# A change to a kernel

A Trainium2 kernel in raw Bass. Each change is traced through the code before it is run; then its result is given, and at the end why.

## The inputs

From the reference program:

~~~python
kernel_name = 'mk_macaron_d1_jaxref_r8_b98d78'
_drawn_inputs = setup_inputs
def setup_inputs(seed: int=0):
    np.random.seed(seed)
    _w = jnp.asarray
    def _L0_attn_setup():
        import jax, jax.numpy as jnp
        import numpy as np
        B, N, D = (2, 256, 128)
        H = 16
        HD = D // H
        NEG = -1e+30
        key = jax.random.key(seed)
        ks = jax.random.split(key, 6)
        s = 0.02
        return {'x': jax.random.normal(ks[0], (B, N, D), dtype=jnp.float32), 'Wq': jax.random.normal(ks[1], (D, D), dtype=jnp.float32) * s, 'Wk': jax.random.normal(ks[2], (D, D), dtype=jnp.float32) * s, 'Wv': jax.random.normal(ks[3], (D, D), dtype=jnp.float32) * s, 'Wo': jax.random.normal(ks[4], (D, D), dtype=jnp.float32) * s, 'Wf': jax.random.normal(ks[5], (D, H), dtype=jnp.float32) * s}
    _L0_attn_in = _L0_attn_setup()
    def _L0_ffn_setup():
        import jax, jax.numpy as jnp
        import numpy as np
        TOP_K = 2
        key = jax.random.key(seed)
        k1, k2, k3 = jax.random.split(key, 3)
        B, S, H, E = (4, 256, 128, 8)
        hidden_states = jax.random.normal(k1, (B, S, H), dtype=jnp.float32)
        Wg = jax.random.normal(k2, (H, E), dtype=jnp.float32) * H ** (-0.5)
        We = jax.random.normal(k3, (E, H, H), dtype=jnp.float32) * H ** (-0.5)
        be = jnp.zeros((E, H), dtype=jnp.float32)
        return {'hidden_states': hidden_states, 'Wg': Wg, 'We': We, 'be': be}
    _L0_ffn_in = _L0_ffn_setup()
    _d = {'L0_attn_x': _L0_attn_in['x'], 'L0_attn_Wq': _L0_attn_in['Wq'], 'L0_attn_Wk': _L0_attn_in['Wk'], 'L0_attn_Wv': _L0_attn_in['Wv'], 'L0_attn_Wo': _L0_attn_in['Wo'], 'L0_attn_Wf': _L0_attn_in['Wf'], 'L0_ffn_Wg': _L0_ffn_in['Wg'], 'L0_ffn_We': _L0_ffn_in['We'], 'L0_ffn_be': _L0_ffn_in['be']}
    _x0 = _d['L0_attn_x']
    _d['L0_attn_x'] = jax.random.normal(jax.random.fold_in(jax.random.key(seed), 1), (16, 256, 128), dtype=_x0.dtype)
    del _x0
    return _d
def setup_inputs(seed=0):
    import zlib
    import numpy as np
    out = dict(_drawn_inputs(seed))
    spreads = {'L0_ffn_be': (0.0, 0.1)}
    factors = {'L0_attn_Wq': 8.0, 'L0_attn_Wk': 8.0, 'L0_attn_Wf': 7.049}
    for name, (base, spread) in spreads.items():
        noise = np.random.default_rng([zlib.crc32(name.encode()), seed]).standard_normal(out[name].shape)
        drawn = base * np.exp(spread * noise) if base else spread * noise
        out[name] = jnp.asarray(drawn.astype(out[name].dtype))
    for name, factor in factors.items():
        out[name] = (out[name] * factor).astype(out[name].dtype)
    return out
~~~

## The kernel

This version passes the check below. Parts that the changes do not touch are left out, as marked.

~~~python
import concourse.bass as bass
from concourse import mybir
from contextlib import ExitStack
FP32 = mybir.dt.float32
FP32R = mybir.dt.float32r
BF16 = mybir.dt.bfloat16
U32 = mybir.dt.uint32
ALU = mybir.AluOpType
ACT = mybir.ActivationFunctionType
AX = mybir.AxisListType
P = 128
EPS = 1e-5
BANK = 512
def at_least(eng, sem, value):
    if isinstance(value, int) and value <= 0:
        return
    eng.wait_ge(sem, value)
def wait_apart(eng, sem, value, counted):
    eng.wait_ge(sem, value)
    eng.sem_inc(counted, 1)
def run_steps(eng, step, first, last, body, unroll, after=None):
    lo, hi = body
    for i in range(first, lo):
        step(i, i)
        if after is not None:
            after(i)
    with eng.Fori(0, (hi - lo) // unroll) as k:
        for part in range(unroll):
            step(k * unroll + (lo + part), lo + part)
    for i in range(hi, last):
        step(i, i)
def run_layers(eng, moe1, attention, moe2, groups, seqs, after=None):
    def moe_steps(part, first, last, after=None):
        run_steps(eng, lambda i, s: [part(i, s, k) for k in range(4)], first, last, (2, groups - 2), 2, after)
    def beside(order, i_attention, moe, i_moe):
        for at, which in enumerate(order):
            done = order[:at].count(which)
            if which == "a":
                attention(i_attention, i_attention, done)
            else:
                moe(i_moe, i_moe, done)
    moe_steps(moe1, -2, groups - 2, after)
    beside("amamammaaa", -2, moe1, groups - 2)
    beside("amamammaaa", -1, moe1, groups - 1)
    run_steps(eng, lambda i, s: [attention(i, s, k) for k in range(6)], 0, seqs - 1, (2, 2 + (seqs - 5) // 3 * 3), 3)
    beside("amaamamaam", seqs - 1, moe2, -2)
    beside("amaamamaam", seqs, moe2, -1)
    beside("aaaamamamm", seqs + 1, moe2, 0)
    moe_steps(moe2, 1, groups)
def constants(nc, ctx, w, c):
    sem = lambda name: ctx.enter_context(nc.semaphore(name))
    experts_in, small_in, bias_in = sem("experts_in"), sem("small_in"), sem("bias_in")
    filled, zeroed, split_hi, bias_hi = sem("filled"), sem("bias_zeroed"), sem("split_hi"), sem("bias_hi")
    pool_made, weights_split = sem("pool_made"), sem("weights_split")
    E, D = c["E"], P
    def load_weights(sp):
        sp.dma_start(c["we"][:, :, :], w["We"].rearrange("e h d -> h e d")).then_inc(experts_in, 16)
        sp.dma_start(c["wg"][:, :], w["Wg"]).then_inc(experts_in, 16)
    def load_rest(sp):
        sp.wait_ge(zeroed, 1)
        for part in range(3):
            for q in range(4):
# ... lines 63 to 69 left out
    def make(pool):
        nc.gpsimd.memset(c["minus_half"][:, :], -0.5).then_inc(pool_made, 1)
        nc.gpsimd.memset(c["ident"][:, :], 0.0).then_inc(filled, 1)
        nc.gpsimd.memset(c["bias"][:, :], 0.0).then_inc(zeroed, 1)
        pool.wait_ge(filled, 1)
        nc.gpsimd.affine_select(out=c["ident"][:, :], in_=c["ident"][:, :], compare_op=ALU.not_equal, fill=1.0,
                                base=0, pattern=[[-1, P]], channel_multiplier=1).then_inc(filled, 1)
        nc.gpsimd.iota(c["expert_no"][:, :], pattern=[[1, E]], base=0, channel_multiplier=0,
                       allow_small_or_imprecise_dtypes=True).then_inc(pool_made, 1)
        pool.wait_ge(pool_made, 2)
    def split_high(act):
        nc.scalar.preload_act_table_set("natural_log_exp_and_others")
        act.wait_ge(experts_in, 16 * 2)
        nc.scalar.activation(c["we_hi"][:, :], c["we"][:, :, :].rearrange("p e d -> p (e d)"), ACT.Copy).then_inc(split_hi, 1)
        nc.scalar.activation(c["wg_hi"][:, :], c["wg"][:, :], ACT.Copy).then_inc(split_hi, 1)
    def split_low(dve):
        dve.wait_ge(split_hi, 2)
        nc.vector.tensor_tensor(c["wg_lo"][:, :], c["wg"][:, :], c["wg_hi"][:, :].bitcast(FP32), ALU.subtract)
        nc.vector.tensor_tensor(c["we_lo"][:, :], c["we"][:, :, :].rearrange("p e d -> p (e d)"),
                                c["we_hi"][:, :].bitcast(FP32), ALU.subtract).then_inc(weights_split, 1)
        dve.wait_ge(pool_made, 2)
    def split_bias(dve):
        dve.wait_ge(bias_in, 16 * 12)
        nc.vector.tensor_copy(c["bias_split"][:, :], c["bias"][:, :]).then_inc(bias_hi, 1)
        dve.wait_ge(bias_hi, 1)
        nc.vector.tensor_tensor(c["bias_split"][64:96, :], c["bias"][64:96, :],
                                c["bias_split"][64:96, :].bitcast(FP32), ALU.subtract).then_inc(bias_hi, 1)
    return dict(load_weights=load_weights, load_rest=load_rest, make=make, split_high=split_high,
                split_low=split_low, split_bias=split_bias, filled=filled, small_in=small_in,
                weights_split=weights_split, bias_hi=bias_hi)
def moe_tiles(nc, ctx, E, Q, D):
    sb = lambda name, shape, dt: ctx.enter_context(nc.sbuf_tensor("m_" + name, shape, dt))
# ... lines 102 to 127 left out
def moe_layer(nc, ctx, c, made, tiles, banks, x_all, tag, x_dram=None, out_dram=None, before=None):
    E, Q, G = c["E"], 4, x_all.shape[1] // 4
    D = P
    sem = lambda name: ctx.enter_context(nc.semaphore(tag + name))
# ... lines 132 to 151 left out
    CH = 8
    def load_group(sp, g):
        at_least(sp, x_in, g * 16)
        sp.dma_start(x_all[:, bass.ds(g * Q, Q), :],
                     x_dram[bass.ds(g * (Q * P), Q * P), :].rearrange("(q p) d -> p q d", p=P)).then_inc(x_in, 16)
    def store(sp):
        with sp.Fori(0, G) as g:
            sp.wait_ge(upper_used, g * Q + Q)
            sp.dma_start(out_dram[bass.ds(g * (Q * P), Q * P), :].rearrange("(q p) d -> p q d", p=P),
                         x_all[:, bass.ds(g * Q, Q), :]).then_inc(stored, 16)
        sp.wait_ge(stored, 16 * G)
    def gpsimd(pool):
# ... lines 164 to 172 left out
        def rstd_of(n, b):
            pool.wait_ge(eps_done, n)
            nc.gpsimd.tensor_tensor(rstd[:, b], var_eps[:, b], c["minus_half"][:, 0:Q],
                                    ALU.pow).then_inc(rstd_done, 1)
            pool.wait_ge(rstd_done, n)
            nc.gpsimd.tensor_tensor(shift[:, b], neg_mean[:, b], rstd[:, b], ALU.mult).then_inc(shift_done, 1)
        def part(i, s, q):
            N, B, b, n = s + 2 < G, 0 <= s, s % 2, i + 3
            if B:
                add_upper(i, q)
            if q == 0 and N and not (x_dram is not None and s == -1):
                rstd_of(n, b)
            if q == 0 and x_dram is not None and s == -2:
                rstd_of(2, 1)
        return part
    def scalar(act):
        def experts(i, s, q):
            t = i * Q + q
            act.wait_ge(y_ready, t + 1)
            at_least(act, pair_done, t - 1)
            for j in range(4):
                last = nc.scalar.activation(scaled[:, q % 2, j], y_high[q % 2][:, j * D:(j + 1) * D], ACT.Copy,
                                            scale=gates[:, s % 2, q, 4 + j:5 + j])
            last.then_inc(high_used, 1)
        def exp_gap(i):
            act.wait_ge(chain, (i + 1) * CH + 2)
            nc.scalar.activation(egap[:, :], gap[:, :], ACT.Exp).then_inc(egap_ready, 1)
        def part(i, s, q):
            b, n = s % 2, i + 3
            N, A, B = s + 2 < G, -1 <= s and s + 1 < G, 0 <= s
            if q == 0 and B:
                act.wait_ge(gates_t_ready, i + 1)
                nc.scalar.activation(gates_t[:, :], gates_t_view, ACT.Copy).then_inc(gates_t_copied, 1)
            if q == 3 and N:
                act.wait_ge(xt_ready, n)
                nc.scalar.activation(xt_hi[:, b], xt_bank[:, :], ACT.Copy).then_inc(hi_ready, 1)
            if B:
                experts(i, s, q)
# ... lines 211 to 221 left out
    def vector(dve):
# ... lines 223 to 234 left out
        def finish(t, q):
            dve.wait_ge(upper_done, t + 1)
            dve.wait_ge(low_chain, t * 4 + 4)
            nc.vector.tensor_tensor(tile(t), lower[:, q % 2, 3], upper[:, q % 2], ALU.add).then_inc(upper_used, 1)
        def after_link(n, k):
            dve.wait_ge(chain, (n - 1) * CH + k)
# ... lines 241 to 253 left out
        def part(i, s, q):
            N, A, B = s + 2 < G, -1 <= s and s + 1 < G, 0 <= s
# ... lines 256 to 313 left out
            if q == 3 and A:
                after_link(n, 7)
                nc.vector.tensor_copy(gates3[:, 0:3:2], flat.unsqueeze(1).broadcast_to([P, 2, Q * E])).then_inc(chain, 1)
            if B:
                expert(i, s, q, 2)
# ... lines 319 to 331 left out
            if q == 2 and A:
                after_link(n, 5)
                nc.vector.tensor_tensor(hot[:, :, :, :], hot[:, :, :, :],
                                        g12[:, :, :].unsqueeze(3).broadcast_to([P, 2, Q, E]), ALU.mult).then_inc(chain, 1)
            if q == 3 and s == G - 1:
                finish(G * Q - 1, 1)
        return part
    def tensor(pe):
        def experts(i, s, q):
            t = i * Q + q
            b = s % 2
            at_least(pe, low_chain, (t - 1) * 4)
            at_least(pe, high_used, t - 1)
            hi, lo = xt_hi[:, b, q * P:(q + 1) * P], xt_lo[:, b, q * P:(q + 1) * P]
            H = 4 * D
            for k, (x_part, w_part) in enumerate(((hi, c["we_hi"]), (hi, c["we_lo"]), (lo, c["we_hi"]))):
                nc.tensor.matmul(y_low[q % 2][:, :], x_part, w_part[:, 0:H], start=k == 0, stop=k == 2)
                last = nc.tensor.matmul(y_high[q % 2][:, :], x_part, w_part[:, H:2 * H], start=k == 0, stop=k == 2)
            last.then_inc(y_ready, 1)
        def part(i, s, q):
            a, n = (s + 1) % 2, i + 2
            N, A, B = s + 2 < G, -1 <= s and s + 1 < G, 0 <= s
            if s == -1 and q == 0 and x_dram is not None:
                pe.wait_ge(made["weights_split"], 1)
            if s == -2 and q == 3 and x_dram is not None:
                pe.wait_ge(made["filled"], 2)
            if s == 0 and q == 0 and x_dram is None:
                pe.wait_ge(before["attn_done"], 4 * G - 1)
                pe.wait_ge(before["wt_exp"], 2 * G * 12)
            if B:
                experts(i, s, q)
            if q == 0 and B:
                pe.wait_ge(gates_ready, i + 1)
                nc.tensor.transpose(gates_t_view, gates3[:, :, :].rearrange("p k n -> p (k n)").bitcast(FP32),
                                    c["ident"][:, :]).then_inc(gates_t_ready, 1)
                pe.wait_ge(gates_t_copied, i + 1)
                if A:
                    pe.wait_ge(lo_ready, n)
                if s == 0 and x_dram is not None:
                    pe.wait_ge(made["bias_hi"], 2)
                nc.tensor.matmul(bias_bank[:, :], gates_t[:, :], c["bias_split"][:, :],
                                 start=True, stop=True).then_inc(bias_ready, 1)
            if q == 1 and A:
                pe.wait_ge(lo_ready, n)
                for k in range(Q):
                    hi, lo = xt_hi[:, a, k * P:(k + 1) * P], xt_lo[:, a, k * P:(k + 1) * P]
                    nc.tensor.matmul(logits[:, k], hi, c["wg_hi"][:, :], start=True, stop=False)
                    nc.tensor.matmul(logits[:, k], hi, c["wg_lo"][:, :], start=False, stop=False)
                    last = nc.tensor.matmul(logits[:, k], lo, c["wg_hi"][:, :], start=False, stop=True)
                last.then_inc(logits_ready, 1)
            if q == 3 and N:
                pe.wait_ge(xn_done, i + 3)
                if B:
                    pe.wait_ge(bias_added, i + 1)
                else:
                    at_least(pe, lo_ready, n)
                for k in range(Q):
                    last = nc.tensor.transpose(xt_bank[:, k * P:(k + 1) * P], xn[:, k], c["ident"][:, :])
                last.then_inc(xt_ready, 1)
        return part
    return dict(load_group=load_group, store=store, gpsimd=gpsimd, scalar=scalar, vector=vector, tensor=tensor,
                tiles_done=upper_used, high_used=high_used)
def attention_layer(nc, ctx, c, made, banks, x_all, S_LEN, before):
    H, D = c["H"], P
    NSEQ = x_all.shape[1] // 2
    HD = D // H
    NG, NU = 4, H // 4
    HW = 16
    ROWS = 3 * HD + 2
    KR = NG * ROWS
    KM = KR + 2
    KD = KM + 3
    SCALE = float(HD) ** -0.5
    N = S_LEN
    sb = lambda name, shape, dt: ctx.enter_context(nc.sbuf_tensor("a_" + name, shape, dt))
    sem = lambda name: ctx.enter_context(nc.semaphore("a_" + name))
# ... lines 408 to 418 left out
    neg_c = sb("neg_c", [H, N], FP32)
    c_parts = sb("c_parts", [H, 2, N], FP32R)
    wq_dgu = sb("wq_dgu", [P, D], FP32)
    wk_dgu = sb("wk_dgu", [P, D], FP32)
    ones_row = sb("ones_row", [H, N], FP32)
    zero_row = sb("zero_row", [P, N], FP32)
    ones_r = sb("ones_r", [2, NU * N], FP32R)
    q_parts = sb("q_parts", [P, 2, N], FP32R)
    k_parts = sb("k_parts", [P, 2, N], FP32R)
    q_rows = [sb(f"q_rows{b}", [KD, H, N], FP32R) for b in range(3)]
    k_rows = [sb(f"k_rows{b}", [KD, NU, N], FP32R) for b in range(3)]
    v_sb = [sb(f"v{b}", [P, 2 * H // 2, 3, HW], FP32) for b in range(3)]
    neg_max = sb("neg_max", [P, 2, H], FP32)
    max_parts = sb("max_parts", [P, 2, 2, H], FP32R)
    max_t = [sb(f"max_t{t}", [2 * H, P], FP32R) for t in range(2)]
    weights = [sb(f"weights{n}", [P, 8, P], FP32) for n in range(3)]
    out_t = sb("out_t", [P, 2, 2 * P], FP32)
    recip = sb("recip", [P, 2, H], FP32)
    attn = sb("attn", [P, 2, H, HD], FP32)
    attn_t = sb("attn_t", [P, N], FP32)
    ident16 = sb("ident16", [P, P], BF16)
# ... lines 440 to 442 left out
    score_bank = banks[0:2]
    wt_bank = banks[2:4]
# ... lines 445 to 447 left out
    q_ps, k_ps = proj_bank[:, 0:N], proj_bank[:, N:2 * N]
    set_up, zeroed, ones_in, v_zeroed = sem("set_up"), sem("zeroed"), sem("ones_in"), sem("v_zeroed")
    stat_done, mom_done, eps_done = sem("stat_done"), sem("mom_done"), sem("eps_done")
    rstd_done, xn_done = sem("rstd_done"), sem("xn_done")
    xt_ready, xt_copied = sem("xt_ready"), sem("xt_copied")
    f_ready, f_copied, neg_abs_done = sem("f_ready"), sem("f_copied"), sem("neg_abs_done")
    exp_done, log_done, log_sig_done = sem("exp_done"), sem("log_done"), sem("log_sig_done")
    c_done, c_hi_done, c_lo_done = sem("c_done"), sem("c_hi_done"), sem("c_lo_done")
    qk_ready, qk_hi_done, qk_lo_done = sem("qk_ready"), sem("qk_hi_done"), sem("qk_lo_done")
    v_ready, v_copied = sem("v_ready"), sem("v_copied")
    rows_in = sem("rows_in")
    scores_ready, max_done = sem("scores_ready"), sem("max_done")
    max_hi_done, max_split = sem("max_hi_done"), sem("max_split")
    max_t_ready, max_copied = sem("max_t_ready"), sem("max_copied")
    max_in = [sem("max_in0"), sem("max_in1")]
    wt_ready, wt_exp, wt_causal, av_done = sem("wt_ready"), sem("wt_exp"), sem("wt_causal"), sem("av_done")
    later_set, zero_set = sem("later_set"), sem("zero_set")
    out_copied, turned_ready = sem("out_copied"), sem("turned_ready")
    recip_done, attn_done = sem("recip_done"), sem("attn_done")
    attn_t_ready, attn_t_copied = sem("attn_t_ready"), sem("attn_t_copied")
    proj_ready, proj_added = sem("proj_ready"), sem("proj_added")
    dve_waited, sp_waited, pool_waited = sem("dve_waited"), sem("sp_waited"), sem("pool_waited")
    k_stored, q_stored, c_stored, w_ordered = sem("k_stored"), sem("q_stored"), sem("c_stored"), sem("w_ordered")
    LOADS = NG + 1
    raw = lambda tile: tile[(slice(None),) * len(tile.shape)].bitcast(FP32)
    q_dram = nc.dram_tensor("q_stage", (3, 3 * HD, NG, NU, N), FP32, kind="Internal").ap()
    k_dram = nc.dram_tensor("k_stage", (3, ROWS, NG, NU, N), FP32, kind="Internal").ap()
    f_part = lambda s: 2 if s >= 0 else 3
    def constant_rows(sp):
        sp.wait_ge(zeroed, 4)
        ones = ones_r[:, :].bitcast(FP32).rearrange("r (u n) -> r u n", u=NU)
        for b in range(3):
            for g in range(NG):
                sp.dma_start(raw(q_rows[b])[NG * 3 * HD + g:KR:NG, NU * g:NU * (g + 1), :], ones).then_inc(ones_in, 16)
            sp.dma_start(raw(k_rows[b])[KR:KM, :, :], ones).then_inc(ones_in, 16)
        sp.wait_ge(later_set, 5)
        for b in range(3):
            sp.dma_start(raw(q_rows[b])[KM:KD, :, :], later_q[:, :, :].rearrange("a t n -> a (t n)").unsqueeze(1)
                         .broadcast_to([3, H, N])).then_inc(ones_in, 16)
            sp.dma_start(raw(k_rows[b])[KM:KD, :, :], later_k[:, :, :].rearrange("a t n -> a (t n)").unsqueeze(1)
                         .broadcast_to([3, NU, N])).then_inc(ones_in, 16)
    def sync(sp):
        def step(i, s):
            if 0 <= s + 1 < NSEQ:
                b, n = (s + 1) % 3, i + 2
                if 0 <= s:
                    wait_apart(sp, scores_ready, i * 12 + 1, sp_waited)
                at_least(sp, wt_ready, (i - 1) * 12)
                sp.wait_ge(q_stored, n * 16 * 3)
                for g in range(NG):
                    sp.dma_start(raw(q_rows[b])[g:NG * 3 * HD:NG, NU * g:NU * (g + 1), :],
                                 q_dram[b, :, g]).then_inc(rows_in, 16)
                wait_apart(sp, k_stored, n * 16 * 3, sp_waited)
                sp.wait_ge(c_stored, n * 16 * 2)
                sp.dma_start(raw(k_rows[b])[0:KR, :, :], k_dram[b].rearrange("r g u n -> (r g) u n")).then_inc(rows_in, 16)
            if 0 <= s + 2 < NSEQ:
                b, n = (s + 2) % 3, i + 3
                sp.wait_ge(qk_lo_done, n * 2)
                for r, part in enumerate((0, 1, 0)):
                    sp.dma_start(k_dram[b, r * HD:(r + 1) * HD].rearrange("d g u n -> (d g u) n"),
                                 raw(k_parts)[:, part, :]).then_inc(k_stored, 16)
                for r, part in enumerate((0, 0, 1)):
                    sp.dma_start(q_dram[b, r * HD:(r + 1) * HD].rearrange("d g u n -> (d g u) n"),
                                 raw(q_parts)[:, part, :]).then_inc(q_stored, 16)
                sp.wait_ge(c_lo_done, n)
                for part in range(2):
                    sp.dma_start(k_dram[b, 3 * HD + part].rearrange("g u n -> (g u) n"), raw(c_parts)[:, part, :]).then_inc(c_stored, 16)
        run_steps(sp, step, -2, NSEQ + 2, (2, 2 + (NSEQ - 4) // 3 * 3), 3)
    def set_up_rows(pool, b):
        nc.gpsimd.memset(q_rows[b][:, :, :].bitcast(U32), 0).then_inc(zeroed, 1)
    def zero_rows(act, b):
        act.wait_ge(zero_set, 1)
        nc.scalar.activation(q_rows[b][:, :, :], zero_row[0:KD, :].unsqueeze(1).broadcast_to([KD, H, N]),
                             ACT.Copy).then_inc(zeroed, 1)
    def set_up_zero(pool):
        nc.gpsimd.memset(zero_row[:, :], 0.0).then_inc(zero_set, 1)
    def set_up_columns(pool):
        for b in range(3):
            nc.gpsimd.memset(v_sb[b][:, :, :, :], 0.0).then_inc(v_zeroed, 1)
            pool.wait_ge(v_zeroed, b + 1)
            nc.gpsimd.memset(v_sb[b][:, :, 0:3:2, HD:HD + 1], 1.0)
    def set_up_masks(pool):
        nc.gpsimd.memset(ones_r[:, :].bitcast(FP32), 1.0).then_inc(zeroed, 1)
        nc.gpsimd.memset(ones_row[:, :], 1.0)
        nc.gpsimd.memset(ident16[:, :], 0.0)
# ... lines 533 to 549 left out
    def gpsimd(pool):
        def causal(i, s, k):
            wait_apart(pool, wt_exp, i * 12 + 2 * k + 2, pool_waited)
            heads = slice(0, 8) if k < 2 else slice(4, 8)
            diagonal = weights[k % 3][:, heads, :]
            nc.gpsimd.affine_select(out=diagonal, in_=diagonal, compare_op=ALU.is_ge, fill=0.0, base=0,
                                    pattern=[[0, heads.stop - heads.start], [1, P]],
                                    channel_multiplier=-1).then_inc(wt_causal, 1)
        def rstd_of(n):
            pool.wait_ge(eps_done, n)
            nc.gpsimd.tensor_tensor(rstd[:, :], var_eps[:, :], c["minus_half"][:, 0:2], ALU.pow).then_inc(rstd_done, 1)
        def split_max(i, s, t):
            wait_apart(pool, max_done, i * 12 + (12 if t else 4), pool_waited)
            nc.gpsimd.tensor_tensor(max_parts[:, t, 0], neg_max[:, t], zero_row[:, 0:H], ALU.add).then_inc(max_hi_done, 1)
            pool.wait_ge(max_hi_done, i * 2 + t + 1)
            nc.gpsimd.tensor_tensor(max_parts[:, t, 1], neg_max[:, t], max_parts[:, t, 0].bitcast(FP32),
                                    ALU.subtract).then_inc(max_split, 1)
        def part(i, s, j):
            if j == 2 and 0 <= s < NSEQ:
                split_max(i, s, 0)
# ... lines 570 to 577 left out
            if j == 5 and 0 <= s + 2 < NSEQ:
                n = i + 3
                pool.wait_ge(c_done, n)
                at_least(pool, c_stored, (n - 1) * 16 * 2)
                nc.gpsimd.tensor_tensor(c_parts[:, 0], neg_c[:, :], zero_row[0:H, :], ALU.add).then_inc(c_hi_done, 1)
                pool.wait_ge(c_hi_done, n)
                nc.gpsimd.tensor_tensor(c_parts[:, 1], neg_c[:, :], c_parts[:, 0].bitcast(FP32), ALU.subtract).then_inc(c_lo_done, 1)
        return part
    def order_columns(act):
        act.wait_ge(made["small_in"], 16 * 6)
        for ordered, name in ((wq_dgu, "Wq"), (wk_dgu, "Wk")):
            nc.scalar.activation(ordered[:, :].rearrange("p (d g u) -> p d g u", g=NG, u=NU),
                                 c[name][:, :].rearrange("p (g u d) -> p d g u", g=NG, u=NU), ACT.Copy).then_inc(w_ordered, 1)
    def scalar(act):
        def copy_max(i, s, t):
            act.wait_ge(max_t_ready, i * 2 + t + 1)
            at_least(act, max_in[t], i * 16 * 2)
            nc.scalar.activation(max_t[t][:, :], side_bank[0:2 * H, 0:P], ACT.Copy).then_inc(max_copied, 1)
        def send_max(i, s, t):
            act.wait_ge(max_copied, i * 2 + t + 1)
            for k in range(2):
                act.dma_start(raw(q_rows[s % 3])[KR + k:KR + k + 1, :, t * P:(t + 1) * P],
                              raw(max_t[t])[k * H:(k + 1) * H, :]).then_inc(max_in[t], 16)
        def exp(i, s, n):
            act.wait_ge(wt_ready, i * 12 + n + 1)
            if n % 2 == 0:
                at_least(act, av_done, i * 6 + n // 2 - 2)
            half = 4 * (n % 2)
            nc.scalar.activation(weights[n // 2 % 3][:, half:half + 4, :].rearrange("p h n -> p (h n)"),
                                 wt_bank[n % 2][:, :], ACT.Exp).then_inc(wt_exp, 1)
        def copy_out(i, s, t):
            act.wait_ge(av_done, i * 6 + (6 if t else 2))
            nc.scalar.activation(out_t[:, t], out_bank[t][:, 0:2 * P], ACT.Copy).then_inc(out_copied, 1)
        def part(i, s, j):
            S, X, T = 0 <= s < NSEQ, 0 <= s - 1 < NSEQ, 0 <= s - 2 < NSEQ
            V, F, n = 0 <= s + 1 < NSEQ, 0 <= s + 2 < NSEQ, i + 3
            if j == 0 and X:
                copy_max(i - 1, s - 1, 1)
            if j == 2 and V:
                act.wait_ge(v_ready, i + 2)
                at_least(act, av_done, (i - 1) * 6)
                nc.scalar.activation(v_sb[(s + 1) % 3][:, :, 0:3:2, 0:HD],
                                     side_bank[:, 0:2 * D].rearrange("p (n w d) -> p n w d", w=2, d=HD),
                                     ACT.Copy).then_inc(v_copied, 1)
            if j == 3 and S:
                copy_max(i, s, 0)
            if j == f_part(s) + 1 and F:
                act.wait_ge(f_ready, n)
                nc.scalar.activation(f[:, :], proj_bank[0:H, 0:N], ACT.Copy).then_inc(f_copied, 1)
            if j == f_part(s) + 2 and F:
                act.wait_ge(qk_ready, n)
                at_least(act, q_stored, (n - 1) * 16 * 3)
                at_least(act, k_stored, (n - 1) * 16 * 3)
                nc.scalar.activation(q_parts[:, 0, :], q_ps, ACT.Copy, scale=SCALE)
                nc.scalar.activation(k_parts[:, 0, :], k_ps, ACT.Copy).then_inc(qk_hi_done, 1)
            if j == 2 and F:
                act.wait_ge(xt_ready, n)
                nc.scalar.activation(xt[:, :], proj_bank[:, 0:N], ACT.Copy).then_inc(xt_copied, 1)
            if X:
                exp(i - 1, s - 1, 2 * j)
# ... lines 638 to 652 left out
            if j == 4 and T:
                act.wait_ge(attn_t_ready, i - 1)
                nc.scalar.activation(attn_t[:, :], side_bank[:, 0:N], ACT.Copy).then_inc(attn_t_copied, 1)
        return part
    def vector(dve):
        def tile(t):
            return x_all[:, bass.ds(t, 1), :].rearrange("p a d -> p (a d)")
        def row_max(i, s, p):
            dve.wait_ge(scores_ready, i * 12 + p + 1)
            t, first, heads = (0, 4 * p, 4) if p < 4 else (1, 2 * (p - 4), 2)
            nc.vector.tensor_reduce(neg_max[:, t, first:first + heads],
                                    score_bank[p % 2][:, :].rearrange("p (h n) -> p h n", h=heads),
                                    AX.X, ALU.max, negate=True).then_inc(max_done, 1)
        def statistics(q, n):
            for t in range(2):
                last = nc.vector.bn_stats(stats[:, t], tile(q * 2 + t))
            last.then_inc(stat_done, 1)
            wait_apart(dve, stat_done, n, dve_waited)
            for t in range(2):
                last = nc.vector.bn_aggr(moments[:, t], stats[:, t])
            last.then_inc(mom_done, 1)
            dve.wait_ge(mom_done, n)
            nc.vector.tensor_scalar(var_eps[:, :], moments[:, :, 1], EPS, None, ALU.add).then_inc(eps_done, 1)
        def normalised(q, n):
            dve.wait_ge(rstd_done, n)
            for t in range(2):
                last = nc.vector.tensor_scalar(xn[:, t], tile(q * 2 + t), moments[:, t, 0:1], rstd[:, t:t + 1],
                                               ALU.subtract, ALU.mult)
            last.then_inc(xn_done, 1)
        def normalise(i, s, t):
            dve.wait_ge(turned_ready, i * 2 + t + 1)
            out = out_bank[t][:, 0:2 * P].rearrange("p (n r) -> p n r", r=HW)
            nc.vector.reciprocal(recip[:, t], out[:, :, HD]).then_inc(recip_done, 1)
            dve.wait_ge(recip_done, i * 2 + t + 1)
            nc.vector.tensor_tensor(attn[:, t], out[:, :, 0:HD],
                                    recip[:, t].unsqueeze(2).broadcast_to([P, H, HD]), ALU.mult).then_inc(attn_done, 1)
        def part(i, s, j):
            S, X, T, F = 0 <= s < NSEQ, 0 <= s - 1 < NSEQ, 0 <= s - 2 < NSEQ, 0 <= s + 2 < NSEQ
# ... lines 691 to 700 left out
            if j == 3 and 0 <= s + 3 < NSEQ:
                if s <= 0:
                    dve.wait_ge(before["tiles_done"], 2 * (s + 4) if s < 0 else 2 * NSEQ)
                statistics(i + 3, n + 1)
            if j == 4 and 0 <= s + 3 < NSEQ:
# ... lines 706 to 729 left out
            if j == 5 and T:
                dve.wait_ge(proj_ready, i - 1)
                pair = x_all[:, bass.ds((i - 2) * 2, 2), :].rearrange("p t d -> p (t d)")
                nc.vector.tensor_tensor(pair, pair, side_bank[:, 0:2 * D], ALU.add).then_inc(proj_added, 1)
        return part
    def tensor(pe):
        def scores(i, s, p):
            at_least(pe, max_done, i * 12 + p - 1)
            b, bank = s % 3, score_bank[p % 2]
            t, first, heads = (0, 4 * p, 4) if p < 4 else (1, 2 * (p - 4), 2)
            keys = (t + 1) * P
            for n in range(heads):
                h = first + n
                nc.tensor.matmul(bank[:, n * keys:(n + 1) * keys], q_rows[b][0:KR, h, t * P:(t + 1) * P],
                                 k_rows[b][0:KR, h % NU, 0:keys], start=n == 0, stop=False, skip_group_check=True)
            own = bank[:, :].rearrange("p (h n) -> p h n", h=heads)[:, :, keys - P:keys]
            nc.tensor.matmul(own, ident16[:, :], mask16[:, 0:heads, :], start=False, stop=True,
                             skip_group_check=True).then_inc(scores_ready, 1)
        def turned_scores(i, s, n):
            if n == 0:
                pe.wait_ge(max_in[0], (i + 1) * 16 * 2)
            if n == 4:
                pe.wait_ge(max_in[1], (i + 1) * 16 * 2)
            at_least(pe, wt_exp, i * 12 + n - 1)
            b, bank = s % 3, wt_bank[n % 2]
            t, u, jt = (0, n, 0) if n < 4 else (1, (n - 4) // 2, n % 2)
            rows = KD if jt == t else KM
            nc.tensor.matmul(bank[:, :], k_rows[b][0:rows, u, jt * P:(jt + 1) * P],
                             q_rows[b][0:rows, u:H:NU, t * P:(t + 1) * P], start=True, stop=True).then_inc(wt_ready, 1)
        def times_v(i, s, k):
            pe.wait_ge(wt_exp, i * 12 + 2 * k + 2)
            pe.wait_ge(wt_causal, i * 6 + k + 1)
            if k == 0:
                at_least(pe, attn_done, i * 2 - 1)
            if k == 2:
                at_least(pe, attn_done, i * 2)
            b, w = s % 3, weights[k % 3]
            for half in range(2):
                for g in range(NG):
                    u, t, jt = (2 * k + half, 0, 0) if k < 2 else (k - 2, 1, half)
                    last = nc.tensor.matmul(out_bank[t][32 * g:32 * (g + 1), u // 2 * P:(u // 2 + 1) * P],
                                            v_sb[b][:, jt * H // 2 + 2 * g + u // 2, u % 2:u % 2 + 2, :].rearrange("p a c -> p (a c)"),
                                            w[:, 4 * half + g, :], start=jt == 0 and u == 0, stop=jt == t and u % 2 == 1,
                                            skip_group_check=True)
            last.then_inc(av_done, 1)
        def turn_out(i, s, t):
            pe.wait_ge(out_copied, i * 2 + t + 1)
            for u in range(2):
                last = nc.tensor.transpose(out_bank[t][:, u * P:(u + 1) * P], out_t[:, t, u * P:(u + 1) * P], c["ident"][:, :])
            last.then_inc(turned_ready, 1)
        def turn_max(i, s, t):
            pe.wait_ge(max_split, i * 2 + t + 1)
            nc.tensor.transpose(side_bank[0:2 * H, 0:P], max_parts[:, t].rearrange("p k h -> p (k h)").bitcast(FP32),
                                c["ident"][:, :]).then_inc(max_t_ready, 1)
        def part(i, s, j):
            S, X, T = 0 <= s < NSEQ, 0 <= s - 1 < NSEQ, 0 <= s - 2 < NSEQ
            V, F, n = 0 <= s + 1 < NSEQ, 0 <= s + 2 < NSEQ, i + 3
            if s == -2 and j == 0:
                pe.wait_ge(w_ordered, 2)
            if s == 0 and j == 0:
                pe.wait_ge(set_up, 2)
                pe.wait_ge(ones_in, 16 * 3 * (NG + 3))
                pe.wait_ge(before["tiles_done"], 2 * NSEQ)
                pe.wait_ge(before["high_used"], 2 * NSEQ)
            if j == 0 and S:
                pe.wait_ge(rows_in, (i + 1) * 16 * LOADS)
            if S:
                scores(i, s, 2 * j)
                scores(i, s, 2 * j + 1)
            if j == 0 and X:
                pe.wait_ge(max_copied, (i - 1) * 2 + 1)
                at_least(pe, proj_added, i - 2)
                turn_max(i - 1, s - 1, 1)
            if j == 1 and V:
                if X:
                    pe.wait_ge(max_copied, i * 2)
                else:
                    at_least(pe, v_copied, i + 1)
                for t in range(2):
# ... lines 809 to 846 left out
            if j == f_part(s) and F:
                pe.wait_ge(xt_copied, n)
                nc.tensor.matmul(proj_bank[0:H, 0:N], c["Wf"][:, :], xt[:, :], start=True, stop=True).then_inc(f_ready, 1)
            if j == f_part(s) + 1 and F:
                pe.wait_ge(f_copied, n)
                nc.tensor.matmul(q_ps, wq_dgu[:, :], xt[:, :], start=True, stop=True)
                nc.tensor.matmul(k_ps, wk_dgu[:, :], xt[:, :], start=True, stop=True).then_inc(qk_ready, 1)
            if j == 5 and T:
                pe.wait_ge(attn_t_copied, i - 1)
                for t in range(2):
                    last = nc.tensor.matmul(side_bank[:, t * D:(t + 1) * D], attn_t[:, t * P:(t + 1) * P], c["Wo"][:, :],
                                            start=True, stop=True)
                last.then_inc(proj_ready, 1)
        return part
    return dict(constant_rows=constant_rows, sync=sync, set_up_rows=set_up_rows, zero_rows=zero_rows, set_up_zero=set_up_zero,
                set_up_columns=set_up_columns, set_up_masks=set_up_masks,
                order_columns=order_columns, gpsimd=gpsimd, scalar=scalar, vector=vector, tensor=tensor,
                x_done=proj_added, attn_done=attn_done, wt_exp=wt_exp)
def program(nc, x, Wq, Wk, Wv, Wo, Wf, Wg, We, be, out):
    B, N, D = x.shape
    H, E = Wf.shape[1], Wg.shape[1]
    T = B * N // P
    x_rows = x.rearrange("b n d -> (b n) d")
    out_rows = out.rearrange("b n d -> (b n) d")
    with ExitStack() as ctx:
        sb = lambda name, shape, dt: ctx.enter_context(nc.sbuf_tensor(name, shape, dt))
        banks = [ctx.enter_context(nc.psum_tensor(f"bank{i}", [P, BANK], FP32)) for i in range(8)]
# ... lines 874 to 887 left out
        Q, G = 4, T // 4
        tiles = moe_tiles(nc, ctx, E, Q, D)
        moe1 = moe_layer(nc, ctx, c, made, tiles, banks, x_all, "m1_", x_dram=x_rows)
        attention = attention_layer(nc, ctx, c, made, banks, x_all, N, before=moe1)
# ... lines 892 to 895 left out
        def _(sp):
            moe1["load_group"](sp, 0)
            made["load_weights"](sp)
            moe1["load_group"](sp, 1)
            made["load_rest"](sp)
            with sp.Fori(2, G) as g:
                moe1["load_group"](sp, g)
            attention["constant_rows"](sp)
            attention["sync"](sp)
            moe2["store"](sp)
        @block.gpsimd
        def _(pool):
            made["make"](pool)
            attention["set_up_zero"](pool)
            attention["set_up_rows"](pool, 0)
            def after(i):
                if i == -2:
                    attention["set_up_rows"](pool, 1)
                    attention["set_up_columns"](pool)
                if i == -1:
                    attention["set_up_masks"](pool)
            run_layers(pool, moe1["gpsimd"](pool), attention["gpsimd"](pool), moe2["gpsimd"](pool), G, B, after)
        @block.scalar
        def _(act):
            made["split_high"](act)
            def after(i):
                if i == -2:
                    attention["zero_rows"](act, 2)
                if i == -1:
                    attention["order_columns"](act)
            run_layers(act, moe1["scalar"](act), attention["scalar"](act), moe2["scalar"](act), G, B, after)
        @block.vector
        def _(dve):
            run_layers(dve, moe1["vector"](dve), attention["vector"](dve), moe2["vector"](dve), G, B)
        @block.tensor
        def _(pe):
            run_layers(pe, moe1["tensor"](pe), attention["tensor"](pe), moe2["tensor"](pe), G, B)
_INS = ["L0_attn_x", "L0_attn_Wq", "L0_attn_Wk", "L0_attn_Wv", "L0_attn_Wo", "L0_attn_Wf",
        "L0_ffn_Wg", "L0_ffn_We", "L0_ffn_be"]
def kernel(**inputs):
# ... lines 936 to 941 left out
    for name in _INS:
        a = _np.ascontiguousarray(inputs[name])
        arrays[f"in_{name}"] = a
        args.append(nc.dram_tensor(f"in_{name}", a.shape, _mybir.dt.from_np(a.dtype), kind="ExternalInput").ap())
    x = arrays["in_L0_attn_x"]
    args.append(nc.dram_tensor("out_x", x.shape, _mybir.dt.from_np(x.dtype), kind="ExternalOutput").ap())
# ... lines 948 to 951 left out
~~~

## The check

Each version is built for the chip and then run in the instruction-level simulator with its race detector on. The run must end, and the outputs must be finite and agree with the reference within bounds. A version can fail by a data race, a semaphore race, a deadlock, NaN or inf, wrong values, a read of memory that it has not written, or a refusal by the build. The simulator fills memory that was never written with NaN and refuses most reads of bytes that still belong to an earlier tile.

## Change 1, to the kernel above

~~~diff
--- before.py
+++ after.py
@@ -42,7 +42,7 @@
     moe_steps(moe1, -2, groups - 2, after)
     beside("amamammaaa", -2, moe1, groups - 2)
     beside("amamammaaa", -1, moe1, groups - 1)
-    run_steps(eng, lambda i, s: [attention(i, s, k) for k in range(6)], 0, seqs - 1, (2, 2 + (seqs - 5) // 3 * 3), 3)
+    run_steps(eng, lambda i, s: [attention(i, s, k) for k in range(6)], 0, seqs - 1, (2, 2 + (seqs - 5) // 4 * 4), 4)
     beside("amaamamaam", seqs - 1, moe2, -2)
     beside("amaamamaam", seqs, moe2, -1)
     beside("aaaamamamm", seqs + 1, moe2, 0)
@@ -425,9 +425,11 @@
     ones_r = sb("ones_r", [2, NU * N], FP32R)
     q_parts = sb("q_parts", [P, 2, N], FP32R)
     k_parts = sb("k_parts", [P, 2, N], FP32R)
-    q_rows = [sb(f"q_rows{b}", [KD, H, N], FP32R) for b in range(3)]
-    k_rows = [sb(f"k_rows{b}", [KD, NU, N], FP32R) for b in range(3)]
-    v_sb = [sb(f"v{b}", [P, 2 * H // 2, 3, HW], FP32) for b in range(3)]
+    q_rows = [sb(f"q_rows{b}", [KD, H, N], FP32R) for b in range(2)]
+    k_rows = [sb(f"k_rows{b}", [KD, NU, N], FP32R) for b in range(2)]
+    q_dense = [sb(f"q_dense{b}", [KR, NU, N], FP32R) for b in range(2)]
+    k_heads = [sb(f"k_heads{b}", [KR, H, N], FP32R) for b in range(2)]
+    v_sb = [sb(f"v{b}", [P, 2 * H // 2, 3, HW], FP32) for b in range(4)]
     neg_max = sb("neg_max", [P, 2, H], FP32)
     max_parts = sb("max_parts", [P, 2, 2, H], FP32R)
     max_t = [sb(f"max_t{t}", [2 * H, P], FP32R) for t in range(2)]
@@ -455,7 +457,7 @@
     c_done, c_hi_done, c_lo_done = sem("c_done"), sem("c_hi_done"), sem("c_lo_done")
     qk_ready, qk_hi_done, qk_lo_done = sem("qk_ready"), sem("qk_hi_done"), sem("qk_lo_done")
     v_ready, v_copied = sem("v_ready"), sem("v_copied")
-    rows_in = sem("rows_in")
+    rows_in, direct_in, rows_zeroed, dense_set = sem("rows_in"), sem("direct_in"), sem("rows_zeroed"), sem("dense_set")
     scores_ready, max_done = sem("scores_ready"), sem("max_done")
     max_hi_done, max_split = sem("max_hi_done"), sem("max_split")
     max_t_ready, max_copied = sem("max_t_ready"), sem("max_copied")
@@ -470,59 +472,75 @@
     k_stored, q_stored, c_stored, w_ordered = sem("k_stored"), sem("q_stored"), sem("c_stored"), sem("w_ordered")
     LOADS = NG + 1
     raw = lambda tile: tile[(slice(None),) * len(tile.shape)].bitcast(FP32)
-    q_dram = nc.dram_tensor("q_stage", (3, 3 * HD, NG, NU, N), FP32, kind="Internal").ap()
-    k_dram = nc.dram_tensor("k_stage", (3, ROWS, NG, NU, N), FP32, kind="Internal").ap()
+    q_dram = nc.dram_tensor("q_stage", (4, 3 * HD, NG, NU, N), FP32, kind="Internal").ap()
+    k_dram = nc.dram_tensor("k_stage", (4, ROWS, NG, NU, N), FP32, kind="Internal").ap()
     f_part = lambda s: 2 if s >= 0 else 3
+    def two_heads(p):
+        first = (p - 4) // 2 + 2 * NU * (p % 2)
+        return slice(first, first + NU + 1, NU)
     def constant_rows(sp):
-        sp.wait_ge(zeroed, 4)
+        sp.wait_ge(zero_set, 1)
+        for tile in q_rows + k_heads:
+            rows = tile.shape[0]
+            sp.dma_start(raw(tile), zero_row[0:rows, :].unsqueeze(1).broadcast_to([rows, H, N])).then_inc(rows_zeroed, 16)
+        sp.wait_ge(zeroed, 1)
+        sp.wait_ge(rows_zeroed, 16 * 4)
         ones = ones_r[:, :].bitcast(FP32).rearrange("r (u n) -> r u n", u=NU)
-        for b in range(3):
+        for b in range(2):
             for g in range(NG):
                 sp.dma_start(raw(q_rows[b])[NG * 3 * HD + g:KR:NG, NU * g:NU * (g + 1), :], ones).then_inc(ones_in, 16)
             sp.dma_start(raw(k_rows[b])[KR:KM, :, :], ones).then_inc(ones_in, 16)
         sp.wait_ge(later_set, 5)
-        for b in range(3):
+        for b in range(2):
             sp.dma_start(raw(q_rows[b])[KM:KD, :, :], later_q[:, :, :].rearrange("a t n -> a (t n)").unsqueeze(1)
                          .broadcast_to([3, H, N])).then_inc(ones_in, 16)
             sp.dma_start(raw(k_rows[b])[KM:KD, :, :], later_k[:, :, :].rearrange("a t n -> a (t n)").unsqueeze(1)
                          .broadcast_to([3, NU, N])).then_inc(ones_in, 16)
+        sp.wait_ge(dense_set, 2)
+        sp.wait_ge(ones_in, 16 * 2 * (NG + 3))
     def sync(sp):
         def step(i, s):
             if 0 <= s + 1 < NSEQ:
-                b, n = (s + 1) % 3, i + 2
+                b, d, n = (s + 1) % 2, (s + 1) % 4, i + 2
                 if 0 <= s:
                     wait_apart(sp, scores_ready, i * 12 + 1, sp_waited)
-                at_least(sp, wt_ready, (i - 1) * 12)
                 sp.wait_ge(q_stored, n * 16 * 3)
+                sp.dma_start(raw(q_dense[b])[0:NG * 3 * HD, :, :],
+                             q_dram[d].rearrange("r g u n -> (r g) u n")).then_inc(direct_in, 16)
+                wait_apart(sp, k_stored, n * 16 * 3, sp_waited)
+                sp.wait_ge(c_stored, n * 16 * 2)
+                for g in range(NG):
+                    sp.dma_start(raw(k_heads[b])[g:KR:NG, NU * g:NU * (g + 1), :],
+                                 k_dram[d, :, g]).then_inc(direct_in, 16)
+            if 0 <= s < NSEQ:
+                b, d = s % 2, s % 4
+                if 0 < s:
+                    sp.wait_ge(wt_ready, (i - 1) * 12 + 1)
                 for g in range(NG):
                     sp.dma_start(raw(q_rows[b])[g:NG * 3 * HD:NG, NU * g:NU * (g + 1), :],
-                                 q_dram[b, :, g]).then_inc(rows_in, 16)
-                wait_apart(sp, k_stored, n * 16 * 3, sp_waited)
-                sp.wait_ge(c_stored, n * 16 * 2)
-                sp.dma_start(raw(k_rows[b])[0:KR, :, :], k_dram[b].rearrange("r g u n -> (r g) u n")).then_inc(rows_in, 16)
+                                 q_dram[d, :, g]).then_inc(rows_in, 16)
+                sp.dma_start(raw(k_rows[b])[0:KR, :, :], k_dram[d].rearrange("r g u n -> (r g) u n")).then_inc(rows_in, 16)
             if 0 <= s + 2 < NSEQ:
-                b, n = (s + 2) % 3, i + 3
+                d, n = (s + 2) % 4, i + 3
+                at_least(sp, rows_in, (i - 1) * 16 * LOADS)
                 sp.wait_ge(qk_lo_done, n * 2)
                 for r, part in enumerate((0, 1, 0)):
-                    sp.dma_start(k_dram[b, r * HD:(r + 1) * HD].rearrange("d g u n -> (d g u) n"),
+                    sp.dma_start(k_dram[d, r * HD:(r + 1) * HD].rearrange("d g u n -> (d g u) n"),
                                  raw(k_parts)[:, part, :]).then_inc(k_stored, 16)
                 for r, part in enumerate((0, 0, 1)):
-                    sp.dma_start(q_dram[b, r * HD:(r + 1) * HD].rearrange("d g u n -> (d g u) n"),
+                    sp.dma_start(q_dram[d, r * HD:(r + 1) * HD].rearrange("d g u n -> (d g u) n"),
                                  raw(q_parts)[:, part, :]).then_inc(q_stored, 16)
                 sp.wait_ge(c_lo_done, n)
                 for part in range(2):
-                    sp.dma_start(k_dram[b, 3 * HD + part].rearrange("g u n -> (g u) n"), raw(c_parts)[:, part, :]).then_inc(c_stored, 16)
-        run_steps(sp, step, -2, NSEQ + 2, (2, 2 + (NSEQ - 4) // 3 * 3), 3)
-    def set_up_rows(pool, b):
-        nc.gpsimd.memset(q_rows[b][:, :, :].bitcast(U32), 0).then_inc(zeroed, 1)
-    def zero_rows(act, b):
-        act.wait_ge(zero_set, 1)
-        nc.scalar.activation(q_rows[b][:, :, :], zero_row[0:KD, :].unsqueeze(1).broadcast_to([KD, H, N]),
-                             ACT.Copy).then_inc(zeroed, 1)
+                    sp.dma_start(k_dram[d, 3 * HD + part].rearrange("g u n -> (g u) n"), raw(c_parts)[:, part, :]).then_inc(c_stored, 16)
+        run_steps(sp, step, -2, NSEQ + 2, (2, 2 + (NSEQ - 4) // 4 * 4), 4)
+    def set_up_dense(pool):
+        for b in range(2):
+            nc.gpsimd.memset(raw(q_dense[b]), 1.0).then_inc(dense_set, 1)
     def set_up_zero(pool):
         nc.gpsimd.memset(zero_row[:, :], 0.0).then_inc(zero_set, 1)
     def set_up_columns(pool):
-        for b in range(3):
+        for b in range(4):
             nc.gpsimd.memset(v_sb[b][:, :, :, :], 0.0).then_inc(v_zeroed, 1)
             pool.wait_ge(v_zeroed, b + 1)
             nc.gpsimd.memset(v_sb[b][:, :, 0:3:2, HD:HD + 1], 1.0)
@@ -596,7 +614,7 @@
         def send_max(i, s, t):
             act.wait_ge(max_copied, i * 2 + t + 1)
             for k in range(2):
-                act.dma_start(raw(q_rows[s % 3])[KR + k:KR + k + 1, :, t * P:(t + 1) * P],
+                act.dma_start(raw(q_rows[s % 2])[KR + k:KR + k + 1, :, t * P:(t + 1) * P],
                               raw(max_t[t])[k * H:(k + 1) * H, :]).then_inc(max_in[t], 16)
         def exp(i, s, n):
             act.wait_ge(wt_ready, i * 12 + n + 1)
@@ -616,7 +634,7 @@
             if j == 2 and V:
                 act.wait_ge(v_ready, i + 2)
                 at_least(act, av_done, (i - 1) * 6)
-                nc.scalar.activation(v_sb[(s + 1) % 3][:, :, 0:3:2, 0:HD],
+                nc.scalar.activation(v_sb[(s + 1) % 4][:, :, 0:3:2, 0:HD],
                                      side_bank[:, 0:2 * D].rearrange("p (n w d) -> p n w d", w=2, d=HD),
                                      ACT.Copy).then_inc(v_copied, 1)
             if j == 3 and S:
@@ -659,9 +677,9 @@
             return x_all[:, bass.ds(t, 1), :].rearrange("p a d -> p (a d)")
         def row_max(i, s, p):
             dve.wait_ge(scores_ready, i * 12 + p + 1)
-            t, first, heads = (0, 4 * p, 4) if p < 4 else (1, 2 * (p - 4), 2)
-            nc.vector.tensor_reduce(neg_max[:, t, first:first + heads],
-                                    score_bank[p % 2][:, :].rearrange("p (h n) -> p h n", h=heads),
+            t, heads = (0, slice(p, H, NU)) if p < 4 else (1, two_heads(p))
+            nc.vector.tensor_reduce(neg_max[:, t, heads],
+                                    score_bank[p % 2][:, :].rearrange("p (h n) -> p h n", n=(t + 1) * P),
                                     AX.X, ALU.max, negate=True).then_inc(max_done, 1)
         def statistics(q, n):
             for t in range(2):
@@ -735,23 +753,23 @@
     def tensor(pe):
         def scores(i, s, p):
             at_least(pe, max_done, i * 12 + p - 1)
-            b, bank = s % 3, score_bank[p % 2]
-            t, first, heads = (0, 4 * p, 4) if p < 4 else (1, 2 * (p - 4), 2)
+            b, bank = s % 2, score_bank[p % 2]
+            t, u, heads = (0, p, slice(p, H, NU)) if p < 4 else (1, (p - 4) // 2, two_heads(p))
             keys = (t + 1) * P
-            for n in range(heads):
-                h = first + n
-                nc.tensor.matmul(bank[:, n * keys:(n + 1) * keys], q_rows[b][0:KR, h, t * P:(t + 1) * P],
-                                 k_rows[b][0:KR, h % NU, 0:keys], start=n == 0, stop=False, skip_group_check=True)
+            nc.tensor.matmul(bank[:, :], q_dense[b][0:KR, u, t * P:(t + 1) * P], k_heads[b][0:KR, heads, 0:keys],
+                             start=True, stop=False, skip_group_check=True)
+            heads = BANK // keys
             own = bank[:, :].rearrange("p (h n) -> p h n", h=heads)[:, :, keys - P:keys]
             nc.tensor.matmul(own, ident16[:, :], mask16[:, 0:heads, :], start=False, stop=True,
                              skip_group_check=True).then_inc(scores_ready, 1)
         def turned_scores(i, s, n):
             if n == 0:
+                pe.wait_ge(rows_in, (i + 1) * 16 * LOADS)
                 pe.wait_ge(max_in[0], (i + 1) * 16 * 2)
             if n == 4:
                 pe.wait_ge(max_in[1], (i + 1) * 16 * 2)
             at_least(pe, wt_exp, i * 12 + n - 1)
-            b, bank = s % 3, wt_bank[n % 2]
+            b, bank = s % 2, wt_bank[n % 2]
             t, u, jt = (0, n, 0) if n < 4 else (1, (n - 4) // 2, n % 2)
             rows = KD if jt == t else KM
             nc.tensor.matmul(bank[:, :], k_rows[b][0:rows, u, jt * P:(jt + 1) * P],
@@ -763,7 +781,7 @@
                 at_least(pe, attn_done, i * 2 - 1)
             if k == 2:
                 at_least(pe, attn_done, i * 2)
-            b, w = s % 3, weights[k % 3]
+            b, w = s % 4, weights[k % 3]
             for half in range(2):
                 for g in range(NG):
                     u, t, jt = (2 * k + half, 0, 0) if k < 2 else (k - 2, 1, half)
@@ -788,11 +806,11 @@
                 pe.wait_ge(w_ordered, 2)
             if s == 0 and j == 0:
                 pe.wait_ge(set_up, 2)
-                pe.wait_ge(ones_in, 16 * 3 * (NG + 3))
+                pe.wait_ge(ones_in, 16 * 2 * (NG + 3))
                 pe.wait_ge(before["tiles_done"], 2 * NSEQ)
                 pe.wait_ge(before["high_used"], 2 * NSEQ)
             if j == 0 and S:
-                pe.wait_ge(rows_in, (i + 1) * 16 * LOADS)
+                pe.wait_ge(direct_in, (i + 1) * 16 * LOADS)
             if S:
                 scores(i, s, 2 * j)
                 scores(i, s, 2 * j + 1)
@@ -858,7 +876,7 @@
                                             start=True, stop=True)
                 last.then_inc(proj_ready, 1)
         return part
-    return dict(constant_rows=constant_rows, sync=sync, set_up_rows=set_up_rows, zero_rows=zero_rows, set_up_zero=set_up_zero,
+    return dict(constant_rows=constant_rows, sync=sync, set_up_dense=set_up_dense, set_up_zero=set_up_zero,
                 set_up_columns=set_up_columns, set_up_masks=set_up_masks,
                 order_columns=order_columns, gpsimd=gpsimd, scalar=scalar, vector=vector, tensor=tensor,
                 x_done=proj_added, attn_done=attn_done, wt_exp=wt_exp)
@@ -907,10 +925,9 @@
         def _(pool):
             made["make"](pool)
             attention["set_up_zero"](pool)
-            attention["set_up_rows"](pool, 0)
             def after(i):
                 if i == -2:
-                    attention["set_up_rows"](pool, 1)
+                    attention["set_up_dense"](pool)
                     attention["set_up_columns"](pool)
                 if i == -1:
                     attention["set_up_masks"](pool)
@@ -919,8 +936,6 @@
         def _(act):
             made["split_high"](act)
             def after(i):
-                if i == -2:
-                    attention["zero_rows"](act, 2)
                 if i == -1:
                     attention["order_columns"](act)
             run_layers(act, moe1["scalar"](act), attention["scalar"](act), moe2["scalar"](act), G, B, after)
~~~

### Trace

1. Hunks in order.
- `run_layers`: loop becomes (2, 2 + 11//4*4) = (2, 10), unroll 4.
- Tiles: `q_rows`, `k_rows` go from 3 to 2; new `q_dense` [104, 4, 256] ×2 and `k_heads` [104, 16, 256] ×2; `v_sb` 3 to 4.
- Semaphores `direct_in`, `rows_zeroed`, `dense_set`.
- Staging DRAM 3 to 4 slots; `two_heads`; `constant_rows` zeroes by DMA; `sync` loads in two parts; `set_up_dense` replaces `set_up_rows` and `zero_rows`.
- `send_max`, V copy, `times_v`: new indices.
- `row_max`, `scores`: new head order, one matmul per bank.
- `turned_scores` waits on `rows_in`; PE waits on `direct_in`; callers are edited.

2. Loop bounds. Do static `s` and real `i` agree modulo 2 and 4? The attention body has `s` = 2..5 and `i` = k*4 + s, k = 0, 1, so i = 2..9; 10..14 are peeled. Sync runs (2, 14), i = 2..13. A shift by 4 keeps `s % 2` and `s % 4`. Guards: i = 13 gives s + 2 = 15 < 16; attention's i = 9 gives s + 3 = 12. Printed uses of `s % 3` are all replaced; `weights[k % 3]` depends on k only. Lines 691-700, 706-729 and 809-846 are left out, so a `% 3` there cannot be excluded.

3. Space. Per partition, a `q_rows` tile is 16*256*4 = 16 KiB, `k_rows` 4 KiB, `v_sb` 16*3*16*4 = 3 KiB. Change: -16 - 4 + 8 + 32 + 3 = +23 KiB. The total cannot be formed because `moe_tiles` and others are left out. The printed attention tiles came to about 105 KiB, the residual stream is 32 tiles * 512 B = 16 KiB, and the visible MoE shapes suggest some tens more; about 208 KiB is usable, so no overflow is shown.

4. Initialisation. Who writes each byte first?
- `q_rows` and `k_heads`: zero DMAs after `zero_set` 1, four DMAs, `sp.wait_ge(rows_zeroed, 16 * 4)`.
- The ones and later rows then overwrite parts of `q_rows` and fill `k_rows` 104:109. Count: per b, 4 + 1 + 2 = 7, so 14*16 = 224 = `16 * 2 * (NG + 3)`.
- `q_dense`: memset 1.0 over 104 rows; `dense_set` 2 is waited before `sync`, whose load covers rows 0:96, leaving 96:104 at one.
- `zeroed` now has one printed increment, from `ones_r`, against `sp.wait_ge(zeroed, 1)`.

The removed increments of `zeroed` had the printed wait for 4, now lowered. Lines 533-549 are left out; another wait there cannot be checked. Pool reaches `set_up_dense` after MoE step -2, which does not need sync beyond its group loads, so `dense_set` arrives.

5. Algebra of `scores`. Old: row (r, g) of `q_rows` at head h = 4g+u was q for its own g and zero elsewhere, against dense `k_rows`. New: dense `q_dense` against `k_heads[b][g:KR:NG, 4g:4g+4]`, zero for other g. Each head still gets 24 products plus the two c rows times one. For p = 1: heads 1, 5, 9, 13, each with u = 1, and 4*128 = 512 columns. For p = 4: 0, 4; p = 5: 8, 12; p = 11: u = 3, first = 11, heads 11, 15; 2*256 = 512. p = 4..11 covers all 16. `row_max` writes those same head slices in matmul order: 4 outputs at t = 0, 2 at t = 1. The mask's `heads = BANK // keys` gives 4 or 2. Operand legality: 104 contracting rows, 128 stationary columns, 512 moving columns, one PSUM bank; the Trainium skill permits a 512-wide moving operand. The single start matmul covers the bank and the mask matmul adds afterwards on the same engine.

6. Can `q_dense`/`k_heads` be overwritten while read? Sync step s loads s + 1 into slot (s+1)%2, last used by s - 1. It first waits `scores_ready` ≥ 12s + 1, raised by PE's first mask matmul of s. The Trainium skill's TensorE page says MATMULs start and complete in program order, so all scores of s - 1 are finished. At s = 0 slot 1 is only waiting behind score 0, which needs the slot-0 load from s = -1. For s = 14 the wait is 169, loading 15. The buffer question is closed by that wait.

7. `direct_in` counts: one q load and four k loads = 5 = `LOADS`. PE at s waits 80(s+1). Loads of s + 1 start only after PE passed that wait and produced a score, so later increments cannot fill it.

8. `q_rows`/`k_rows` reuse. Step s loads slot s%2 after `wt_ready` ≥ 12(s-1) + 1: the first turned score of s - 1, hence all twelve of s - 2 are complete. At s = 1 the wait is 1; at s = 2, 13; at s = 15, 169. `rows_in` has 5 loads too. PE's `pe.wait_ge(rows_in, (i + 1) * 16 * LOADS)` for s - 1 needs 80s; the loads of s are issued after that turned score, so the count is unambiguous.

9. `at_least(sp, rows_in, (i - 1) * 16 * LOADS)` is suspicious: loads of s are in flight on the same semaphore. At i = 2 it waits for 80. Sync has already seen `wt_ready` ≥ 13, which follows PE's wait for 160. So the value is at least 160 before step 2's loads and the wait is met by completed loads alone. For i = 13 it asks 960 with 1040 already certain. No ambiguity remains.

10. Staging slots. Step s writes slot (s+2)%4, last holding s - 2. Direct reads of s - 2 finished before PE's scores of s - 2; row reads finished by step 9. Reads of s by the row loads follow the stores waited for at step s - 1 (`q_stored`, `k_stored`, `c_stored` with n = s + 1). These waits have only stores through s + 1 issued, so they need every issued increment.

11. `send_max` with two slots. For s, t = 0 it writes rows 104:106 of slot s%2, last read by turned scores of s - 2, in PE step s - 1. Its `max_copied` comes from PE's transpose of maxima in step s, later in PE order. For t = 1 the transpose is in step s + 1, later still. Row loads touch 0:96 only.

12. Cycle test. Sync 0 waits score 1, which needs sync -1's load. Sync 1 waits score 13 and `wt_ready` 1; PE step 1 needs `direct_in` 160 (sync 0) and `rows_in` 80 (sync 0), plus maxima from step 0. Stores for s + 2 come after those waits, but Activation's split for s + 2 needs only stores of s + 1, from sync s - 1; `c_stored` likewise. Nothing in PE step s part 0 needs sync s's later half. At s = 15 only the row load remains, and PE step 16 consumes it at 1280.

13. `v_sb`: V for s + 1 goes into slot (s+1)%4 after `av_done` 6(s-1), covering s - 3, the last holder. `times_v` reads `s % 4`. Slot 3 is set by the fourth trip of `set_up_columns`, `v_zeroed` waited to 4.

14. Weighing. No printed line shows a race, miscount or illegal operand. The riskiest access is the two-slot `q_rows` reload, closed by `sp.wait_ge(wt_ready, (i - 1) * 12 + 1)`. Residual risk lies in the unseen lines and the unformed space total. The forecast is a pass.

Verdict before the run: it passes the check (chance of passing: 84 in 100).

### Result

The version passed the check. It also gave the right result on a Trainium2 chip.

## Why change 1 passed

A near version failed with a semaphore race:

~~~text
SemaphoreRace: SP (I-155) increments semaphore 162:a_direct_in from 80 to 96 and is not ordered after PE (I-5094)'s wait for it >= 80, which can be met by SP (I-140) (incremented it to 32), SP (I-141) (incremented it to 48), SP (I-142) (incremented it to 64), SP (I-143) (incremented it to 80) and also by SP (I-141) (incremented it to 48), SP (I-142) (incremented it to 64), SP (I-143) (incremented it to 80) and this update: on hardware the wait may pass after either.
~~~

From that version to this one:

~~~diff
--- before.py
+++ after.py
@@ -43,5 +43,5 @@
     beside("amamammaaa", -2, moe1, groups - 2)
     beside("amamammaaa", -1, moe1, groups - 1)
-    run_steps(eng, lambda i, s: [attention(i, s, k) for k in range(6)], 0, seqs - 1, (2, 2 + (seqs - 5) // 2 * 2), 2)
+    run_steps(eng, lambda i, s: [attention(i, s, k) for k in range(6)], 0, seqs - 1, (2, 2 + (seqs - 5) // 4 * 4), 4)
     beside("amaamamaam", seqs - 1, moe2, -2)
     beside("amaamamaam", seqs, moe2, -1)
@@ -503,5 +503,6 @@
             if 0 <= s + 1 < NSEQ:
                 b, d, n = (s + 1) % 2, (s + 1) % 4, i + 2
-                at_least(sp, scores_ready, i * 12)
+                if 0 <= s:
+                    wait_apart(sp, scores_ready, i * 12 + 1, sp_waited)
                 sp.wait_ge(q_stored, n * 16 * 3)
                 sp.dma_start(raw(q_dense[b])[0:NG * 3 * HD, :, :],
@@ -514,5 +515,6 @@
             if 0 <= s < NSEQ:
                 b, d = s % 2, s % 4
-                at_least(sp, wt_ready, (i - 1) * 12)
+                if 0 < s:
+                    sp.wait_ge(wt_ready, (i - 1) * 12 + 1)
                 for g in range(NG):
                     sp.dma_start(raw(q_rows[b])[g:NG * 3 * HD:NG, NU * g:NU * (g + 1), :],
@@ -532,5 +534,5 @@
                 for part in range(2):
                     sp.dma_start(k_dram[d, 3 * HD + part].rearrange("g u n -> (g u) n"), raw(c_parts)[:, part, :]).then_inc(c_stored, 16)
-        run_steps(sp, step, -2, NSEQ + 2, (2, 2 + (NSEQ - 4) // 2 * 2), 2)
+        run_steps(sp, step, -2, NSEQ + 2, (2, 2 + (NSEQ - 4) // 4 * 4), 4)
     def set_up_dense(pool):
         for b in range(2):
~~~

The easiest place to break is the count on `direct_in`. PE waits for 80(s+1) before the scores of s, while sync step s issues five more loads for s + 1 on the same semaphore. `wait_apart(sp, scores_ready, i * 12 + 1, sp_waited)` keeps them apart: score 12s + 1 is the first of sequence s, and PE issues it only after passing that wait.

The near version had `at_least(sp, scores_ready, i * 12)`. At i = 0 this returns without waiting, and later 12i proves only sequence s - 1. Its message fits: PE (I-5094) waits for 80, the first five loads, and SP (I-155) raises 80 to 96, the sixth load, ordered neither after that wait nor after the increments it counts. The rule is in the message, and the Trainium skill's DMA page agrees: a DMA's engines finish independently, so a later DMA's early increments can fill an earlier count.

The `wt_ready` line gained the same + 1, which likely protects `rows_in` alike; the message does not name it. The near version also unrolled by 2 with slots taken modulo 4: sequence 5 would be staged in slot 1 (i = 3, s = 3) and loaded from slot 3 (i = 4, s = 2). Not run beyond the race; unrolling by 4 removes it.

The trace in hindsight. The forecast was right. Step 7 decided it, with step 6's + 1; step 8 closed the like risk on `rows_in`, and step 2 the modulo-4 slots.

Step 3 is false: "came to about 105 KiB". The printed attention tiles sum to 100.75 KiB before the change and 123.75 KiB after it. Step 10 is false: "only stores through s+1 issued". At step s - 1's waits, stores through s have been issued, s + 1 sequences in all; those for s + 1 follow later in that step, so the conclusion stands.

Steps 2, 3 and 4 left doubts on unprinted lines: another `% 3`, the space total, another wait on `zeroed`. The pass settles that none breaks the build or the simulated run; the chip gave the right result too.

To carry over. When loads for the next sequence share a counted DMA semaphore with the current one, check that the issuing queue first waits for something the consumer does after passing its own wait, or for the counted loads themselves to complete, including the first trip where a zero-valued wait vanishes. When slot counts change, check that the unroll factor is a multiple of each modulus taken of the static `s`.
